# A change to a kernel

A Trainium2 kernel in raw Bass. Each change is traced through the code before it is run; then its result is given, and at the end why.

## The inputs

From the reference program:

~~~python
kernel_name = 'mk_conv_seq_d4_conv_nchw128_r2_a26876'
~~~

The reference program's inputs, by name, type and shape:

~~~text
x: float32 [4, 64, 32, 32]
L0_conv_w1: float32 [64, 64]
L0_conv_b1: float32 [64]
L0_conv_w2: float32 [64, 64]
L0_conv_b2: float32 [64]
L0_conv_w3: float32 [64, 64]
L0_conv_b3: float32 [64]
L0_conv_wd1: float32 [64, 64]
L0_conv_bd1: float32 [64]
L0_conv_wd2: float32 [64, 64]
L0_conv_bd2: float32 [64]
L0_conv_alpha: float32 []
L1_conv_w1: float32 [64, 64, 3, 3]
L1_conv_alpha1: float32 [1]
L1_conv_gamma1: float32 [64]
L1_conv_beta1: float32 [64]
L1_conv_w2: float32 [64, 64, 3, 3]
L1_conv_alpha2: float32 [1]
L1_conv_gamma2: float32 [64]
L1_conv_beta2: float32 [64]
L2_conv_w1: float32 [64, 64, 3, 3]
L2_conv_w2: float32 [64, 64, 3, 3]
L2_conv_gamma1: float32 [64]
L2_conv_beta1: float32 [64]
L2_conv_mean1: float32 [64]
L2_conv_var1: float32 [64]
L2_conv_gamma2: float32 [64]
L2_conv_beta2: float32 [64]
L2_conv_mean2: float32 [64]
L2_conv_var2: float32 [64]
L3_conv_w1: float32 [16, 64]
L3_conv_g1: float32 [16]
L3_conv_b1: float32 [16]
L3_conv_x_min: float32 [16, 4]
L3_conv_x_max: float32 [16, 4]
L3_conv_y_min: float32 [16, 4]
L3_conv_y_max: float32 [16, 4]
L3_conv_g2: float32 [64]
L3_conv_b2: float32 [64]
~~~

## The kernel

This version passes the check below. Parts that the changes do not touch are left out, as marked.

~~~python
from contextlib import ExitStack
import concourse.bass as bass
from concourse import mybir
F32 = mybir.dt.float32
BF16 = mybir.dt.bfloat16
F32R = mybir.dt.float32r
ALU = mybir.AluOpType
ACT = mybir.ActivationFunctionType
AX = mybir.AxisListType
NB, C, H, W = 4, 64, 32, 32
S2 = W // 2
HW = H * W
HALF = H * S2
JT = HW // 128
PITCH = S2 + 1
PAD = 1 + (H + 2) * PITCH + 1
OC, BOX = 16, 4
EPS = 1e-5
MAGIC = 12582912.0
QN, QP = -4.0, 3.0
LEVELS = 15.0
PIECES = 8
LSQ_G = float((C * C * 9 * QP) ** -0.5)
# ... lines 24 to 26 left out
P_COLS = 326
K_ID, K_SWAP, K_SUM8, K_AVGQ, K_IR, K_IR1, K_JW, K_JW1, K_MASK, K_PART, K_EPS = (
    0, 128, 256, 384, 512, 544, 576, 608, 640, 644, 652)
K_MAGIC = 653
K_COLS = 654
HEAD = 6
WA_COLS = 640 + HEAD
NA, NBW = 384, 192
WARM = 7
RELU_DVE = (15,)
SUM_POOL = (0, 1, 2, 3)
D_AFTER = 3
H_BANK, HT_BANK, AVG_BANK = 6, 4, 5
HT_BANKS = (4, 5)
F_BANKS = (6, 6, 4, 4, 5, 2, 0, 7)
F_AVG_BANK = 1
BANKS = ((6, 4, 5, 0), (7, 1, 2, 3))
def c_after(b):
    return 5
def b_after(b):
    return 1 if b == 0 else 0
def attention_uses():
    uses = [("C", 0), ("B", 0)]
    for b in range(NB):
        for t in range(JT):
            uses.append(("S", b * JT + t))
            if b == 0 and t == 1:
                uses.append(("D", 0))
            if b + 1 < NB and t in (b_after(b), c_after(b), D_AFTER):
                uses.append(({b_after(b): "B", c_after(b): "C", D_AFTER: "D"}[t], b + 1))
    return uses
def build(nc, x, wa, wconv, par, cst, out):
    uses = attention_uses()
    by_act, by_dve = [], []
    for n, (kind, _) in enumerate(uses):
        by_act.append((by_act[-1] if by_act else 0) + (kind != "D"))
        by_dve.append((by_dve[-1] if by_dve else 0) + (kind == "D"))
    act_after = {u: by_act[n] for n, u in enumerate(uses)}
    slot_of = {u: n % 3 for n, u in enumerate(uses)}
    with ExitStack() as ctx:
        def sb(name, shape, dt=F32):
            return ctx.enter_context(nc.sbuf_tensor(name, [128] + shape, dt))
        def sem(name):
            return ctx.enter_context(nc.semaphore(name))
        def sems(name, n):
            return [sem(f"{name}{i}") for i in range(n)]
        parm = sb("parm", [P_COLS])
        consts = sb("consts", [K_COLS])
# ... lines 75 to 100 left out
        lsq_sq, lsq_gain, bn_std, bn_rstd, bn_mg = (sb(n, [2]) for n in (
            "lsq_sq", "lsq_gain", "bn_std", "bn_rstd", "bn_mg"))
        bn_a = sb("bn_a", [2])
        bn_b = sb("bn_b", [2])
        hst = sb("hst", [6])
        hmv = sb("hmv", [2])
# ... lines 107 to 117 left out
        def sa(name, shape, dt=F32):
            return att.enter_context(nc.sbuf_tensor(name, [128] + shape, dt))
# ... lines 120 to 135 left out
        cols_blk = sb("cols_blk", [C, NB, W])
        y2 = sb("y2", [NB, HALF])
        y3 = sb("y3", [NB, HALF])
        tmp = sb("tmp", [NB, HALF])
        tmpo = sb("tmpo", [NB, HALF])
        x15 = sb("x15", [NB, HALF])
# ... lines 142 to 146 left out
        xf, fo, ts = (box_t[:, i, :].rearrange("q (o n) -> q o n", o=OC) for i in range(3))
        ps = ctx.enter_context(nc.psum_tensor("ps", [128, 8, 512], F32))
        def slot(u):
            n = slot_of[u]
            return ps[:, 2 * n:2 * n + 2, :].rearrange("q a n -> q (a n)")
        y_of = (y1, y2, y3)
        def block_copy(q, half, copy):
            rows, m = slice(32 * q, 32 * q + 32), 32 * q + 16 * half
            return copy(hblk[rows, :, m:m + 16],
                        ps[rows, HT_BANKS[half], 256 * half:256 * half + 256].rearrange("q (m o) -> q o m", o=OC))
        def image(part, b, kh=1, ds=0, q=slice(0, 128)):
            first = 1 + PITCH * kh + ds
            return img[q, part, b, first:first + H * PITCH].rearrange("q (r s) -> q r s", s=PITCH)[:, :, 0:S2]
        def head(p):
            return wbc[:, 256 + p:257 + p]
        def as_rows(t):
            return t.rearrange("q (r s) -> q r s", s=S2)
        x_in = sems("x_in", NB)
        par_in, wa_in, cst_in, wconv_in = (sem(n) for n in ("par_in", "wa_in", "cst_in", "wconv_in"))
        w_sum, w_fold, w_val, biases = (sem(n) for n in ("w_sum", "w_fold", "w_val", "biases"))
        warm_zero, b_first = sem("warm_zero"), sem("b_first")
        wdd_in, edge_sum, edge_clip = sem("wdd_in"), sem("edge_sum"), sem("edge_clip")
        act_step, d_done = sem("act_step"), sem("d_done")
        bc_ready, d_ready, s_ready = sem("bc_ready"), sem("d_ready"), sem("s_ready")
        max_ready, rz_ready, dz_ready, pv_done = sem("max_ready"), sem("rz_ready"), sem("dz_ready"), sem("pv_done")
        gen = sems("gen", 3)
        hi_done, lo_done, sides_done = sem("hi_done"), sem("lo_done"), sem("sides_done")
        conv_done = sems("conv_done", 4)
        wq_ready = sems("wq_ready", 4)
        wq_zero, borders_zero, hblk_zero = (sem(n) for n in ("wq_zero", "borders_zero", "hblk_zero"))
        tanh_done, wmax_part, wmax_done = sem("tanh_done"), sem("wmax_part"), sem("wmax_done")
        rows_ready, cols_ready, cols_placed = sem("rows_ready"), sem("cols_ready"), sem("cols_placed")
        wp_ready, id_ready = sem("wp_ready"), sem("id_ready")
        ev_var, ev_sqrt, ev_ready = sem("ev_var"), sem("ev_sqrt"), sem("ev_ready")
        bn_stat, bn_own, bn_other, bn_var, bn_sqrt, bn_ready = (sems(n, 2) for n in (
            "bn_stat", "bn_own", "bn_other", "bn_var", "bn_sqrt", "bn_ready"))
        sum_ready = sem("sum_ready")
        q_relu, q_int, q_ready = sem("q_relu"), sem("q_int"), sem("q_ready")
        x15_ready, xi_ready, xi_up = sem("x15_ready"), sem("xi_ready"), sem("xi_up")
        h_raw, h_stat, h_all, h_var, h_sqrt, h_ab, h_ready = (sem(n) for n in (
            "h_raw", "h_stat", "h_all", "h_var", "h_sqrt", "h_ab", "h_ready"))
        tr_ready, hblk_act, hblk_dve = sem("tr_ready"), sem("hblk_act"), sem("hblk_dve")
        t_ready, ts_act, f_ready = sem("t_ready"), sem("ts_act"), sem("f_ready")
        xt_ready, xf_ready = sem("xt_ready"), sem("xf_ready")
        f_stat, f_avg, f_dev_done, f_sqr, f_vavg, f_var, f_sqrt, f_bias, f_scale, f_add = (sem(n) for n in (
            "f_stat", "f_avg", "f_dev_done", "f_sqr", "f_vavg", "f_var", "f_sqrt", "f_bias", "f_scale", "f_add"))
        f_lin, f_sum, f_out, f_out_pool = sem("f_lin"), sem("f_sum"), sem("f_out"), sem("f_out_pool")
        chain = sem("dve_chain")
        pchain = sem("pool_chain")
        stored, f_out_dve = sem("stored"), sem("f_out_dve")
        warm = spin[:]
        block = ctx.enter_context(nc.Block())
        @block.sync
        def _(sp):
            sp.dma_start(xd[:, 0, :], x[:, 0:HALF]).then_inc(x_in[0], 16)
            sp.wait_ge(wa_in, 16)
# ... lines 203 to 222 left out
        def _(pe):
            mm = nc.tensor.matmul
            pe.wait_ge(warm_zero, 1)
            def keep_warm(n):
                for _ in range(n):
                    mm(ps[:, 6, :], warm[:, 0:128], warm, start=True, stop=True)
            keep_warm(WARM)
            def wait_slot(n):
                if n >= 3:
                    if uses[n - 3][0] == "D":
                        pe.wait_ge(d_done, by_dve[n - 3])
                    else:
                        pe.wait_ge(act_step, by_act[n - 3])
                        if n == 4:
                            pe.wait_ge(b_first, 2)
            def project(n, kind, b):
# ... lines 239 to 241 left out
                if kind == "C":
                    if b >= 2:
                        pe.wait_ge(gen[0], b - 1)
                    for p in range(2):
                        q, across = slice(64 * p, 64 * p + 64), slice(64 - 64 * p, 128 - 64 * p)
# ... lines 247 to 250 left out
                    last.then_inc(bc_ready, 1)
                    return
                if kind == "D" and b == 0:
                    pe.wait_ge(w_val, 1)
                if kind == "D":
# ... lines 256 to 260 left out
                    last.then_inc(d_ready, 1)
                    return
                for p in range(2):
                    q = slice(64 * p, 64 * p + 64)
                    last = mm(o[:, 512 * p:512 * p + 512], wbc[q, 0:128], xd[q, b, :], start=True, stop=True)
                last.then_inc(bc_ready, 1)
            def scores(n, g):
# ... lines 268 to 273 left out
                elif g == JT // 2:
                    pe.wait_ge(act_step, 2)
                elif g > 0 and t == 0:
                    pe.wait_ge(act_step, act_after[("B", b)])
                    pe.wait_ge(act_step, act_after[("C", b)])
# ... lines 279 to 286 left out
            def values(g):
                b, t = divmod(g, JT)
                y = ps[:, 6 + b % 2, :]
                if g == 0:
                    mm(y, wds[:], xd[:, b, :], start=True, stop=False)
                pe.wait_ge(dz_ready, g + 1)
                for p in range(2):
                    last = mm(y[64 * p:64 * p + 64, :], dz[:, g % 4, :], probs[:, g % 3, 512 * p:512 * p + 512],
                              start=False, stop=t == JT - 1)
                last.then_inc(pv_done, 1)
            pe.wait_ge(wa_in, 16)
            for n, (kind, i) in enumerate(uses):
                if kind == "S":
                    scores(n, i)
                    if i == 1:
                        pe.wait_ge(w_sum, 2)
                        mm(ps[:, 7, 0:64], wdd[0:64, 0:128], wds[0:64, 0:64], start=True, stop=True)
                        mm(ps[:, 7, 64:128], b3b[0:64, :], wds[0:64, 0:64], start=True, stop=True).then_inc(w_fold, 1)
                    if i % 2 and i >= 3:
                        values(i - 3)
                        values(i - 2)
                else:
                    project(n, kind, i)
            def arrived(k, b, part):
                if k == 3:
                    pe.wait_ge(q_ready, b + 1)
                else:
                    pe.wait_ge((hi_done, lo_done)[part], NB * k + b + 1)
            def main_taps(k, b, part, begin=True, stop=False):
                arrived(k, b, part)
                for kh in range(3):
                    last = mm(ps[:, BANKS[k % 2][b], :], wq[:, k, kh, :], image(part, b, kh),
                              start=begin and part == kh == 0, stop=stop and kh == 2)
                if stop:
                    last.then_inc(conv_done[k], 1)
            def side_taps(k, even, odd, begin=False, stop=False, stops=None):
                n, down = (3, 0) if k < 2 else (2, 1)
                last = (1 if k < 3 else 0, n - 1)
                for part in range(last[0] + 1):
                    for a in range(n):
                        ends = stops or ((even, odd) if stop else ())
                        end = (part, a) == last
                        o = mm(ps[:, BANKS[k % 2][odd], :], wq[64:128, k, 3 + a, :],
                               image(part, odd, a + down, -1, slice(64, 128)),
                               start=begin and part == a == 0, stop=end and odd in ends)
                        e = mm(ps[:, BANKS[k % 2][even], :], wq[0:64, k, 3 + a, :],
                               image(part, even, a, 1, slice(0, 64)), start=False, stop=end and even in ends)
                for i, last_tap in ((odd, o), (even, e)):
                    last_tap.then_inc(conv_done[k] if i in ends else sides_done, 1)
            swaps = [0]
            def swap_images():
                swaps[0] += 2
                pe.wait_ge(sides_done, swaps[0])
            def swap_image():
                swaps[0] += 1
                pe.wait_ge(sides_done, swaps[0])
            def convolve(k, b, begin=True):
                main_taps(k, b, 0, begin)
                if k < 3:
                    main_taps(k, b, 1, begin)
            def finish(k):
                side_taps(k, 0, 1)
                arrived(k, 3, 0)
                arrived(k, 3, 1)
                side_taps(k, 2, 3, begin=True)
                swap_images()
                side_taps(k, 1, 0, stop=True)
                swap_images()
                side_taps(k, 3, 2, stops=(2,))
                swap_image()
                main_taps(k, 3, 0, begin=False)
                main_taps(k, 3, 1, begin=False, stop=True)
            def keep_busy(n, bank):
                for _ in range(n):
                    mm(ps[:, bank, :], ident_bf[:], spin[:], start=True, stop=True)
            def average(k):
                spare = BANKS[1 - k][3]
                keep_busy(4, spare)
                pe.wait_ge(bn_stat[k], NB)
                mm(ps[:, BANKS[1 - k][1], 0:6 * NB], consts[:, K_SWAP:K_SWAP + 128],
                   st[:, k].rearrange("q b n -> q (b n)"), start=True, stop=True).then_inc(bn_other[k], 1)
                keep_busy((8, 11)[k], spare)
            pe.wait_ge(wq_ready[0], 5)
            pe.wait_ge(borders_zero, 3)
            pe.wait_ge(id_ready, 1)
            pe.wait_ge(gen[0], NB - 1)
            main_taps(0, 0, 0)
            main_taps(0, 0, 1)
            values(NB * JT - 2)
            pe.wait_ge(act_step, act_after[("S", NB * JT - 3)])
            main_taps(0, 1, 0)
            main_taps(0, 1, 1)
            values(NB * JT - 1)
            convolve(0, 2)
            pe.wait_ge(act_step, act_after[("S", NB * JT - 2)])
            finish(0)
            average(0)
            pe.wait_ge(wq_ready[1], 5)
            for b in range(NB - 1):
                convolve(1, b)
            finish(1)
            average(1)
            pe.wait_ge(wq_ready[2], 7)
            for b in range(NB - 1):
                convolve(2, b)
            finish(2)
            pe.wait_ge(wq_ready[3], 7)
            convolve(3, 0)
            convolve(3, 1)
            side_taps(3, 0, 1)
            swap_images()
            side_taps(3, 1, 0, stop=True)
            convolve(3, 2)
            arrived(3, 3, 0)
            side_taps(3, 2, 3, begin=True)
            swap_images()
            side_taps(3, 3, 2, stops=(2,))
            swap_image()
            main_taps(3, 3, 0, begin=False, stop=True)
            pe.wait_ge(wp_ready, 1)
            pe.wait_ge(id_ready, 1)
            def residual(b, s):
                col = xi[:, b, :].rearrange("q (r s) -> q r s", s=S2)[:, :, s]
                pick = ident_bf[:].rearrange("q (p o x) -> q p o x", p=2, x=BOX)
                for x_ in range(BOX):
                    last = mm(ps[32 * x_:32 * x_ + 32, BANKS[1][b], 32 * s:32 * s + 32], col, pick[:, :, :, x_],
                              start=True, stop=True)
                return last
            def bottleneck(*images):
                pe.wait_ge(xi_ready, images[-1] + 1)
                for i in range(3):
                    for b in images:
                        last = mm(ps[32 * b:32 * b + 32, H_BANK, :], wp[:, i, :], xi[:, b, :],
                                  start=i == 0, stop=i == 2)
                return last
            def residuals(b, h):
                pe.wait_ge(xi_ready, b + 1)
                for s in range(8 * h, 8 * h + 8):
                    last = residual(b, s)
                last.then_inc(xt_ready, 1)
# ... lines 427 to 430 left out
            residuals(1, 0)
            keep_busy(2, BANKS[0][3])
            pe.wait_ge(h_stat, 1)
            mm(ps[:, AVG_BANK, 0:48], consts[:, K_SUM8:K_SUM8 + 128], h_parts[:].rearrange("q i n -> q (i n)"),
               start=True, stop=True).then_inc(h_all, 1)
            residuals(1, 1)
            keep_busy(2, BANKS[0][3])
            residuals(2, 0)
            keep_busy(1, BANKS[0][3])
            for sq in range(4):
                if sq % 2 == 0:
# ... lines 442 to 453 left out
            def box_rows(g):
                pe.wait_ge(xf_ready, g + 1)
                for o in range(4 * g, 4 * g + 4):
                    last = mm(ps[:, BANKS[1][g], 128 * (o % 4):128 * (o % 4) + 128], hblk[:, o, :], rows_w[:, o, :],
                              start=True, stop=True)
                last.then_inc(t_ready, 1)
            def box_columns(g):
                pe.wait_ge(ts_act, g + 1)
                for o in range(4 * g, 4 * g + 4):
                    for x_ in range(BOX):
                        last = mm(ps[32 * x_:32 * x_ + 32, F_BANKS[o // 2], 128 * (o % 4):128 * (o % 4) + 128],
                                  ts[:, o, 32 * x_:32 * x_ + 32],
                                  cols_blk[:, BOX * o + x_].rearrange("q b j -> q (b j)"), start=True, stop=True)
                    if o % 2:
                        last.then_inc(f_ready, 1)
            def final_means(h):
                pe.wait_ge(f_stat, h + 1)
                mm(ps[:, F_AVG_BANK, 0:48], consts[:, K_AVGQ:K_AVGQ + 128],
                   st2[:, 8 * h:8 * h + 8, :].rearrange("q o n -> q (o n)"), start=True, stop=True).then_inc(f_avg, 1)
            def final_variances(h):
                pe.wait_ge(f_sqr, h + 1)
                mm(ps[:, F_AVG_BANK, 64:80], consts[:, K_AVGQ:K_AVGQ + 128],
                   f_sq[:, 8 * h:8 * h + 8, :].rearrange("q o n -> q (o n)"), start=True, stop=False)
                mm(ps[:, F_AVG_BANK, 64:80], consts[:, K_AVGQ:K_AVGQ + 128],
                   st2[:, 8 * h:8 * h + 8, 2:6:3], start=False, stop=True).then_inc(f_vavg, 1)
# ... lines 479 to 491 left out
        def _(act):
            act.dma_start(wbc[:], wa[:, 0:256 + HEAD]).then_inc(wa_in, 16)
            def run(o, i, f, **kw):
                return nc.scalar.activation(o, i, f, **kw)
            def b_out(b):
                act.wait_ge(bc_ready, 2 * b + 1)
                run(b32[:, b % 2, :], slot(("B", b)), ACT.Identity, bias=head(P_B1)).then_inc(act_step, 1)
            def c_out(b):
                act.wait_ge(bc_ready, 2 * b + 2)
                run(c32[:, b % 2, :], slot(("C", b))[:, 0:HALF], ACT.Identity, bias=nb2[:], scale=-1.0)\
                    .then_inc(act_step, 1)
            def exponentials(g):
                act.wait_ge(max_ready, g + 1)
                if g >= 3:
                    act.wait_ge(pv_done, g - 2)
                run(probs[:, g % 3, :], slot(("S", g)), ACT.Exp, bias=nmax[:, g:g + 1], scale=-1.0,
                    accum_out=zsum[:, g:g + 1]).then_inc(act_step, 1)
            def image_out(k, b, src, func, **kw):
                run(image(0, b), as_rows(src), func, **kw).then_inc(hi_done, 1)
                run(y_of[k][:, b, :], src, func, **kw).then_inc(gen[k], 1)
            def block0_out(b):
                act.wait_ge(pv_done, JT * (b + 1))
                image_out(0, b, ps[:, 6 + b % 2, :], ACT.Identity, bias=bd[:])
            act.wait_ge(warm_zero, 1)
            run(zsum[:, 0:1], warm[:, 0:1], ACT.Exp)
            act.wait_ge(biases, 2)
            act.wait_ge(bc_ready, 1)
            run(c32[:, 0, :], slot(("C", 0))[:, 0:HALF], ACT.Identity, bias=nb2[:], scale=-1.0).then_inc(act_step, 1)
            act.wait_ge(bc_ready, 2)
            run(b32[:, 0, HALF:HW], slot(("B", 0))[:, HALF:HW], ACT.Identity, bias=head(P_B1))\
                .then_inc(act_step, 1)
            for kind, i in uses:
                if kind != "S":
                    continue
                b, t = divmod(i, JT)
                exponentials(i)
                if b + 1 < NB:
                    if t == b_after(b):
                        b_out(b + 1)
                    if t == c_after(b):
                        c_out(b + 1)
                if t == 3 and b >= 1:
                    block0_out(b - 1)
                if i in (18, 20):
                    k = 2 if i == 18 else 3
                    act.wait_ge(wconv_in, 16)
                    run(wraw[:, k, 0:512], wraw[:, k, 0:512], ACT.Tanh).then_inc(tanh_done, 1)
            block0_out(NB - 1)
            act.wait_ge(ev_var, 1)
            run(ev_rstd[:], ev_var_r[:], ACT.Sqrt).then_inc(ev_sqrt, 1)
            act.wait_ge(cst_in, 16)
            act.wait_ge(bn_var[0], 1)
            run(bn_std[:, 0:1], mv[:, 0, 1:2], ACT.Sqrt, bias=consts[:, K_EPS:K_EPS + 1], scale=lsq_sq[:, 0:1]).then_inc(bn_sqrt[0], 1)
            act.wait_ge(bn_ready[0], 2)
            for b in range(NB):
                image_out(1, b, ps[:, BANKS[0][b], :], ACT.Relu, bias=bn_b[:, 0:1], scale=bn_a[:, 0:1])
            act.wait_ge(cols_ready, PIECES)
            for b in range(NB):
                run(cols_blk[:, :, b, :], box_t[:, 2, :].rearrange("q (k j) -> q k j", j=W), ACT.Copy,
                    scale=consts[:, K_MASK + b:K_MASK + b + 1]).then_inc(cols_placed, 1)
            act.wait_ge(bn_var[1], 1)
            run(bn_std[:, 1:2], mv[:, 1, 1:2], ACT.Sqrt, bias=consts[:, K_EPS:K_EPS + 1], scale=lsq_sq[:, 1:2]).then_inc(bn_sqrt[1], 1)
            act.wait_ge(bn_ready[1], 2)
            act.wait_ge(ev_ready, 1)
            def inner(b):
                act.wait_ge(conv_done[2], b + 1)
                act.wait_ge(gen[2], b + 1)
                run(tmp[:, b, :], ps[:, BANKS[0][b], :], ACT.Relu, bias=ev_bias[:, 0:1], scale=ev_scale[:, 0:1])\
                    .then_inc(q_relu, 1)
            def outer_out(b):
                act.wait_ge(sum_ready, b + 1)
                image_out(2, b, tmp[:, b, :], ACT.Relu, bias=bn_b[:, 1:2])
            def outer_clip(b):
                act.wait_ge(xi_up, b + 1)
                run(xi[:, b, :], tmpo[:, b, :], ACT.Relu, bias=consts[:, K_MAGIC:K_MAGIC + 1]).then_inc(xi_ready, 1)
            for b in range(NB):
                outer_out(b)
            for b in range(NB):
                inner(b)
            for b in range(NB - 1):
                outer_clip(b)
            def x_out(b):
                act.wait_ge(xt_ready, 2 * (b + 1))
                run(xf[:, :, 32 * b:32 * b + 32], ps[:, BANKS[1][b], :].rearrange("q (j o) -> q o j", o=OC), ACT.Copy,
                    scale=1.0 / LEVELS).then_inc(xf_ready, 1)
            def rows_out(g):
                act.wait_ge(t_ready, g + 1)
                run(ts[:, 4 * g:4 * g + 4, :].rearrange("q o n -> q (o n)"), ps[:, BANKS[1][g], :], ACT.Copy)\
                    .then_inc(ts_act, 1)
            act.wait_ge(rows_ready, PIECES)
            x_out(0)
            act.wait_ge(h_var, 1)
            run(h_std[:], hmv[:, 1:2], ACT.Sqrt, bias=consts[:, K_EPS:K_EPS + 1], scale=LEVELS ** -2).then_inc(h_sqrt, 1)
            act.wait_ge(h_ab, 2)
            for half in range(2):
                s_ = slice(8 * half, 8 * half + 8)
                run(hs[:].rearrange("q (s r) -> q s r", r=H)[:, s_, :],
                    ps[:, H_BANK, :].rearrange("q (r s) -> q s r", s=S2)[:, s_, :],
                    ACT.Relu, bias=h_b[:], scale=h_a[:]).then_inc(h_ready, 1)
            act.wait_ge(hblk_zero, 1)
            for half in range(2):
                act.wait_ge(tr_ready, half + 1)
                for q in range(2):
                    block_copy(q, half, lambda o, i: run(o, i, ACT.Copy)).then_inc(hblk_act, 1)
            x_out(1)
            rows_out(0)
# ... lines 598 to 602 left out
            def final_sqrt(h):
                act.wait_ge(f_var, h + 1)
                run(f_std[:, 8 * h:8 * h + 8], f_v[:, 8 * h:8 * h + 8], ACT.Sqrt, bias=consts[:, K_EPS:K_EPS + 1],
                    scale=1.0 / 64).then_inc(f_sqrt, 1)
            act.wait_ge(cst_in, 16)
            final_sqrt(0)
            act.wait_ge(f_scale, 1)
            act.wait_ge(f_bias, 1)
            for o in SUM_POOL:
                run(fo[:, o, :], ps[:, F_BANKS[o // 2], 128 * (o % 4):128 * (o % 4) + 128], ACT.Identity,
                    bias=f_b[:, o:o + 1], scale=f_a[:, o:o + 1]).then_inc(f_lin, 1)
            def final_relu(o):
                act.wait_ge(f_add, o + 1 - len(SUM_POOL))
                run(fo[:, o, :], fo[:, o, :], ACT.Relu, bias=f_b[:, o:o + 1]).then_inc(f_out, 1)
            final_sqrt(1)
            final_relu(4)
# ... lines 619 to 626 left out
        def _(dve):
            V = nc.vector
            links = [0]
            def link(ins):
                links[0] += 1
                ins.then_inc(chain, 1)
                dve.wait_ge(chain, links[0])
# ... lines 634 to 639 left out
            dve.wait_ge(wa_in, 16)
            V.tensor_scalar(nb2[:], head(P_B2), -1.0, None, ALU.mult).then_inc(biases, 1)
            V.tensor_tensor(bd[:], head(P_BD1), head(P_BD2), ALU.add).then_inc(biases, 1)
            V.tensor_copy(b3b[:], head(P_B3).to_broadcast([128, 128])).then_inc(w_sum, 1)
            def first_half_of_b():
                dve.wait_ge(bc_ready, 2)
                for cols in (slice(0, 128), slice(128, HALF)):
                    V.tensor_scalar(b32[:, 0, cols], slot(("B", 0))[:, cols], head(P_B1), None, ALU.add)\
                        .then_inc(b_first, 1)
            def value_weights():
                dve.wait_ge(w_fold, 1)
                alpha = head(P_ALPHA)
                V.tensor_scalar(wval[:], ps[:, 7, 0:64], alpha, None, ALU.mult).then_inc(w_val, 1)
                link(V.tensor_scalar(brow[:], ps[:, 7, 64:128], alpha, None, ALU.mult))
            def d_out(b):
                dve.wait_ge(d_ready, b + 1)
                if b >= 2:
                    dve.wait_ge(dz_ready, JT * (b - 1))
                both = slot(("D", b)).rearrange("q (p n) -> q p n", p=2)[:, :, 0:256]
                V.tensor_tensor(d32[:, b % 2].rearrange("q (p t) c -> q p t c", p=2),
                                both.rearrange("q p (t c) -> q p t c", c=C),
                                brow[:].unsqueeze(1).unsqueeze(1).to_broadcast([128, 2, JT // 2, C]), ALU.add)\
                    .then_inc(d_done, 1)
            def normalise(g):
                b, t = divmod(g, JT)
                dve.wait_ge(act_step, act_after[("S", g)])
                V.reciprocal(rz[:, g:g + 1], zsum[:, g:g + 1]).then_inc(rz_ready, 1)
                dve.wait_ge(rz_ready, g + 1)
                if t == 0:
                    dve.wait_ge(d_done, b + 1)
                if g >= 4:
                    dve.wait_ge(pv_done, g - 3)
                V.tensor_scalar(dz[:, g % 4, :], d32[:, b % 2, t, :], rz[:, g:g + 1], None, ALU.mult)\
                    .then_inc(dz_ready, 1)
            def low_part(k, b):
                dve.wait_ge(hi_done, NB * k + b + 1)
                dve.wait_ge(gen[k], b + 1)
                V.tensor_tensor(image(1, b), as_rows(y_of[k][:, b, :]), image(0, b).bitcast(F32), ALU.subtract)\
                    .then_inc(lo_done, 1)
            def place_b(k, src, nbw):
                for half in range(2):
                    q = slice(64 * half, 64 * half + 64)
                    o = slice(64 * (1 - half), 64 * (1 - half) + 64)
                    yield wq[q, k, 3:3 + nbw, o], src[q, NA:NA + 64 * nbw].rearrange("q (a n) -> q a n", n=64)
            def lsq_parts():
                dve.wait_ge(par_in, 16)
                la = parm[:, P_LA:P_LA + 2]
                link(V.tensor_scalar(lsq_t[:], la, LSQ_G, None, ALU.mult))
                link(V.tensor_tensor(lsq[:], la, lsq_t[:], ALU.subtract))
            def lsq_scale():
                link(V.tensor_tensor(lsq[:], lsq_t[:], lsq[:], ALU.add))
                link(V.reciprocal(lsq_r[:], lsq[:]))
            def lsq_gains():
                link(V.tensor_tensor(lsq_sq[:], lsq[:], lsq[:], ALU.mult))
                link(V.tensor_tensor(lsq_gain[:], lsq[:], parm[:, P_L1G:P_L1G + 2], ALU.mult))
            def inner_variances():
                link(V.tensor_scalar(ev_add[:], parm[:, P_L2V:P_L2V + 2], EPS, None, ALU.add))
                V.reciprocal(ev_var_r[:], ev_add[:]).then_inc(ev_var, 1)
            def lsq_clip(k):
                dve.wait_ge(wconv_in, 16)
                link(V.tensor_scalar(wtmp[:, k, :], wraw[:, k, :], lsq_r[:, k:k + 1], QP, ALU.mult, ALU.min))
            def lsq_round(k):
                w = wtmp[:, k, :]
                link(V.tensor_scalar(w, w, QN, MAGIC, ALU.max, ALU.add))
            def lsq_main(k):
                dve.wait_ge(wq_zero, 1)
                V.tensor_scalar(wq[:, k, 0:3, :], wtmp[:, k, 0:NA].rearrange("q (a n) -> q a n", n=128), MAGIC, None,
                                ALU.subtract).then_inc(wq_ready[k], 3)
            def lsq_side(k):
                for o, i in place_b(k, wtmp[:, k, :], 3):
                    V.tensor_scalar(o, i, MAGIC, None, ALU.subtract).then_inc(wq_ready[k], 1)
            def tanh_max(k):
                dve.wait_ge(tanh_done, k - 1)
                V.tensor_reduce(wmax[:, k - 2:k - 1], wraw[:, k, 0:NA], AX.X, ALU.max, apply_absolute_value=True)\
                    .then_inc(wmax_part, 1)
            def tanh_scale():
                dve.wait_ge(wmax_done, 1)
                link(V.tensor_scalar(wden[:], wmax_all[:], 2.0, None, ALU.mult))
                link(V.reciprocal(wden[:], wden[:]))
            def tanh_weights(k):
                n = NA + 128
                w = wtmp[:, k - 2, 0:n]
                dve.wait_ge(wq_ready[k - 2], 5)
                link(V.tensor_scalar(w, wraw[:, k, 0:n], wden[:, k - 2:k - 1], 0.5, ALU.mult, ALU.add))
                link(V.tensor_scalar(w, w, LEVELS, MAGIC, ALU.mult, ALU.add))
                V.tensor_scalar(wq[:, k, 0:3, :], w[:, 0:NA].rearrange("q (a n) -> q a n", n=128), MAGIC,
                                LEVELS / 2, ALU.subtract, ALU.subtract).then_inc(wq_ready[k], 3)
                for o, i in place_b(k, w, 2):
                    V.tensor_scalar(o, i, MAGIC, LEVELS / 2, ALU.subtract, ALU.subtract).then_inc(wq_ready[k], 1)
                dve.wait_ge(wq_ready[k], 5)
                V.memset(wq[0:64, k, 0, 64:128].bitcast(F32), 0.0).then_inc(wq_ready[k], 1)
                V.memset(wq[64:128, k, 2, 0:64].bitcast(F32), 0.0).then_inc(wq_ready[k], 1)
            first_half_of_b()
            dve.wait_ge(wdd_in, 16)
            V.tensor_tensor(wds[:], wdd[:, 128:256], wdd[:, 256:384], ALU.add).then_inc(w_sum, 1)
            for kind, i in uses:
                if kind == "D" and i >= 1:
                    d_out(i)
                if kind != "S":
# ... lines 739 to 741 left out
                V.tensor_reduce(nmax[:, i:i + 1], slot(("S", i)), AX.X, ALU.min).then_inc(max_ready, 1)
# ... lines 743 to 748 left out
                if b >= 1:
                    if t == 7:
                        low_part(0, b - 1)
                if i == 5:
                    lsq_parts()
# ... lines 754 to 771 left out
            normalise(NB * JT - 1)
            low_part(0, NB - 1)
            lsq_clip(1)
            lsq_round(1)
            lsq_main(1)
            lsq_side(1)
            def normalisation(k):
                c = slice(k, k + 1)
                both = ps[:, BANKS[1 - k][1]:BANKS[1 - k][2] + 1, 0:6 * NB]
                V.tensor_copy(both[:, 1, :], st[:, k].rearrange("q b n -> q (b n)")).then_inc(bn_own[k], 1)
                dve.wait_ge(bn_own[k], 1)
                dve.wait_ge(bn_other[k], 1)
                V.bn_aggr(mv[:, k, :], both).then_inc(bn_var[k], 1)
                dve.wait_ge(bn_var[k], 1)
                link(V.scalar_tensor_tensor(bn_mg[:, c], mv[:, k, 0:1], -1.0, lsq_gain[:, c], ALU.mult, ALU.mult))
                dve.wait_ge(bn_sqrt[k], 1)
                link(V.reciprocal(bn_rstd[:, c], bn_std[:, c]))
                V.tensor_tensor(bn_a[:, c], bn_rstd[:, c], lsq_gain[:, c], ALU.mult).then_inc(bn_ready[k], 1)
                V.scalar_tensor_tensor(bn_b[:, c], bn_mg[:, c], bn_rstd[:, c], parm[:, P_L1B + k:P_L1B + k + 1],
                                       ALU.mult, ALU.add).then_inc(bn_ready[k], 1)
                dve.wait_ge(bn_ready[k], 2)
            def inner_normalisation():
                eg, eb, em = (parm[:, p:p + 2] for p in (P_L2G, P_L2B, P_L2M))
                dve.wait_ge(ev_sqrt, 1)
                link(V.tensor_tensor(ev_gain[:], ev_rstd[:], eg, ALU.mult))
                link(V.tensor_tensor(ev_shift[:], em, ev_gain[:], ALU.mult))
                link(V.tensor_tensor(ev_add[:], eb, ev_shift[:], ALU.subtract))
                link(V.tensor_scalar(ev_bias[:], ev_add[:], LEVELS, None, ALU.mult))
                link(V.tensor_scalar(ev_scale[:, 0:1], ev_gain[:, 0:1], 2.0, None, ALU.mult))
                V.tensor_scalar(ev_scale[:, 1:2], ev_gain[:, 1:2], 2.0 / LEVELS, None, ALU.mult).then_inc(ev_ready, 1)
                dve.wait_ge(ev_ready, 1)
            def link_stats(k, b):
                dve.wait_ge(conv_done[k], b + 1)
                V.bn_stats(st[:, k, b, :], ps[:, BANKS[k][b], :]).then_inc(bn_stat[k], 1)
                dve.wait_ge(bn_stat[k], b + 1)
            for b in range(NB - 1):
                link_stats(0, b)
            link_stats(0, 3)
            normalisation(0)
            for b in range(NB):
                low_part(1, b)
            tanh_weights(2)
            tanh_weights(3)
            inner_normalisation()
            for b in range(NB):
                link_stats(1, b)
            normalisation(1)
            def add_residual(b):
                V.scalar_tensor_tensor(tmp[:, b, :], ps[:, BANKS[1][b], :], bn_a[:, 1:2], y1[:, b, :],
                                       ALU.mult, ALU.add).then_inc(sum_ready, 1)
            def round_inner(b):
                v = tmp[:, b, :]
                dve.wait_ge(q_relu, b + 1)
                V.tensor_scalar(q_in[:, b % 2, :], v, MAGIC, MAGIC, ALU.add, ALU.subtract).then_inc(q_int, 1)
                dve.wait_ge(q_int, b + 1)
                V.tensor_scalar(image(0, b), as_rows(q_in[:, b % 2, :]), LEVELS, None, ALU.min).then_inc(q_ready, 1)
            def outer(b):
                v = tmpo[:, b, :]
                dve.wait_ge(conv_done[3], b + 1)
                dve.wait_ge(x15_ready, b + 1)
                link(V.scalar_tensor_tensor(v, ps[:, BANKS[1][b], :], ev_scale[:, 1:2], x15[:, b, :],
                                            ALU.mult, ALU.add))
                if b < NB - 1:
                    V.tensor_scalar(v, v, MAGIC, MAGIC + LEVELS, ALU.add, ALU.min).then_inc(xi_up, 1)
                    return
                link(V.tensor_scalar(xi[:, b, :], v, MAGIC, MAGIC, ALU.add, ALU.subtract))
                dve.wait_ge(xi_ready, b)
                V.tensor_scalar(xi[:, b, :], xi[:, b, :], 0.0, LEVELS, ALU.max, ALU.min).then_inc(xi_ready, 1)
            add_residual(0)
            add_residual(1)
            add_residual(2)
            low_part(2, 0)
            add_residual(3)
            low_part(2, 1)
            low_part(2, 2)
            low_part(2, 3)
            for b in range(NB):
                round_inner(b)
# ... lines 850 to 853 left out
            V.tensor_tensor(h_parts[:], hst[:].unsqueeze(1).to_broadcast([128, 8, 6]),
                            consts[:, K_PART:K_PART + 8].unsqueeze(2).to_broadcast([128, 8, 6]), ALU.mult)\
                .then_inc(h_stat, 1)
            link(V.tensor_scalar(h_gain[:], parm[:, P_G1:P_G1 + 1], 1.0 / LEVELS, None, ALU.mult))
            dve.wait_ge(h_all, 1)
            V.bn_aggr(hmv[:], ps[:, AVG_BANK, 0:48]).then_inc(h_var, 1)
# ... lines 860 to 863 left out
            V.tensor_tensor(h_a[:], h_rstd[:], h_gain[:], ALU.mult).then_inc(h_ab, 1)
            V.scalar_tensor_tensor(h_b[:], h_mg[:], h_rstd[:], parm[:, P_BT1:P_BT1 + 1], ALU.mult, ALU.add)\
                .then_inc(h_ab, 1)
            dve.wait_ge(hblk_zero, 1)
# ... lines 868 to 871 left out
            def box(o):
                return ps[:, F_BANKS[o // 2], 128 * (o % 4):128 * (o % 4) + 128]
            def final_stats(o):
                dve.wait_ge(f_ready, o // 2 + 1 if o >= 8 else 2 * (o // 4) + 2)
                return V.bn_stats(st2[:, o, :], box(o))
            def eight(h):
                return slice(8 * h, 8 * h + 8)
            def both(h, first, n=3):
                return ps[:, F_AVG_BANK, first:first + 8 * n].rearrange("q (o n) -> q o n", n=n)
            def final_deviations(h):
                c = eight(h)
                dve.wait_ge(f_avg, h + 1)
                dve.wait_ge(f_stat, h + 1)
                link(V.tensor_reduce(f_mean[:, c], both(h, 0, 6)[:, :, 1:5:3], AX.X, ALU.add))
                V.tensor_tensor(f_dev[:, c], st2[:, c, 1:5:3], f_mean[:, c].unsqueeze(2).to_broadcast([128, 8, 2]),
                                ALU.subtract).then_inc(f_dev_done, 1)
                dve.wait_ge(f_dev_done, h + 1)
                V.scalar_tensor_tensor(f_sq[:, c], f_dev[:, c], 64.0, f_dev[:, c], ALU.mult, ALU.mult)\
                    .then_inc(f_sqr, 1)
            def final_variance(h):
                dve.wait_ge(f_vavg, h + 1)
                V.tensor_reduce(f_v[:, eight(h)], both(h, 64, 2), AX.X, ALU.add).then_inc(f_var, 1)
            def final_scale(h):
                c, p = eight(h), slice(P_G2 + 8 * h, P_G2 + 8 * h + 8)
                dve.wait_ge(f_sqrt, h + 1)
                link(V.reciprocal(f_rstd[:, c], f_std[:, c]))
                V.tensor_tensor(f_a[:, c], f_rstd[:, c], parm[:, p], ALU.mult).then_inc(f_scale, 1)
                dve.wait_ge(f_scale, h + 1)
            def final_shift(h):
                c, p = eight(h), slice(P_BT2 + 8 * h, P_BT2 + 8 * h + 8)
                link(V.tensor_tensor(f_mg[:, c], f_mean[:, c], f_a[:, c], ALU.mult))
                V.tensor_tensor(f_b[:, c], parm[:, p], f_mg[:, c], ALU.subtract).then_inc(f_bias, 1)
            def final_sum(o):
                V.scalar_tensor_tensor(fo[:, o, :], box(o), f_a[:, o:o + 1], xf[:, o, :], ALU.mult, ALU.add)\
                    .then_inc(f_add, 1)
            def final_relu(o):
                dve.wait_ge(f_bias, 2)
                dve.wait_ge(f_add, o + 1 - len(SUM_POOL))
                V.tensor_scalar(fo[:, o, :], fo[:, o, :], f_b[:, o:o + 1], 0.0, ALU.add, ALU.max)\
                    .then_inc(f_out_dve, 1)
            for o in range(8):
# ... lines 913 to 936 left out
        def _(pool):
            G = nc.gpsimd
            links = [0]
            def link(ins):
                links[0] += 1
                ins.then_inc(pchain, 1)
                pool.wait_ge(pchain, links[0])
# ... lines 944 to 948 left out
            def pieces(t):
                n = C * W // PIECES
                return [t[:, n * p:n * (p + 1)] for p in range(PIECES)]
            def edge(i, offset, table):
                n = C // PIECES
                for p in range(PIECES):
                    G.tensor_tensor(edge_buf[i][:, n * W * p:n * W * (p + 1)].rearrange("q (k j) -> q k j", j=W),
                                    parm[:, offset + n * p:offset + n * (p + 1)].unsqueeze(2).to_broadcast([128, n, W]),
                                    consts[:, table:table + W].unsqueeze(1).to_broadcast([128, n, W]), ALU.add)\
                        .then_inc(edge_sum, 1)
                pool.wait_ge(edge_sum, PIECES * (i + 1))
                for v in pieces(edge_buf[i]):
                    G.tensor_scalar(v, v, 1.0, 0.0, ALU.min, ALU.max).then_inc(edge_clip, 1)
            pool.wait_ge(par_in, 16)
            w1 = parm[:, P_W1:P_W1 + OC]
# ... lines 964 to 976 left out
            for hi, lo in zip(pieces(edge_buf[2]), pieces(edge_buf[3])):
                G.tensor_tensor(lo, hi, lo, ALU.subtract).then_inc(cols_ready, 1)
            for hi, lo in zip(pieces(edge_buf[0]), pieces(edge_buf[1])):
                G.tensor_tensor(hi, hi, lo, ALU.subtract).then_inc(rows_ready, 1)
            pool.wait_ge(wmax_part, 2)
            G.partition_all_reduce(wmax_all[:], wmax[:], 128, bass.bass_isa.ReduceOp.max).then_inc(wmax_done, 1)
            pool.wait_ge(wmax_done, 1)
            pool.wait_ge(pv_done, NB * JT)
# ... lines 985 to 987 left out
            for b in range(NB):
                pool.wait_ge(gen[2], b + 1)
                G.tensor_scalar(x15[:, b, :], y3[:, b, :], LEVELS, ev_bias[:, 1:2], ALU.mult, ALU.add)\
                    .then_inc(x15_ready, 1)
            def pool_sum(o):
                pool.wait_ge(f_lin, SUM_POOL.index(o) + 1)
                G.tensor_tensor(fo[:, o, :], fo[:, o, :], xf[:, o, :], ALU.add).then_inc(f_sum, 1)
                pool.wait_ge(f_sum, SUM_POOL.index(o) + 1)
                G.tensor_scalar(fo[:, o, :], fo[:, o, :], 0.0, None, ALU.max).then_inc(f_out_pool, 1)
            pool.wait_ge(xf_ready, NB)
            for o in SUM_POOL:
# ... lines 999 to 1019 left out
def kernel(**inputs):
# ... lines 1021 to 1025 left out
    def twice(m, axis=0):
        return np.concatenate([m, m], axis=axis)
    l0 = {n: a["L0_conv_" + n] for n in ("w1", "w2", "w3", "wd1", "wd2")}
    def diagonal(m):
        z = np.zeros_like(m)
        return np.concatenate([np.concatenate([m, z], axis=1), np.concatenate([z, m], axis=1)])
    def column(v, n=1):
        return np.tile(np.ravel(v), n)[:, None]
# ... lines 1034 to 1037 left out
    def taps(w, picks):
        t = w.transpose(1, 2, 3, 0)
        return np.concatenate([np.concatenate([t[:, kh, kw, :] for kh, kw in picks[p]], axis=1) for p in range(2)])
# ... lines 1041 to 1046 left out
    def everywhere(v):
        return np.broadcast_to(np.ravel(v)[None], (128, np.size(v)))
# ... lines 1049 to 1061 left out
    args = [nc.dram_tensor(n, v.shape, mybir.dt.from_np(v.dtype), kind="ExternalInput").ap() for n, v in sent.items()]
    args.append(nc.dram_tensor("out", (128, OC * 128), F32, kind="ExternalOutput").ap())
# ... lines 1064 to 1068 left out
~~~

## The check

Each version is built for the chip and then run in the instruction-level simulator with its race detector on. The run must end, and the outputs must be finite and agree with the reference within bounds. A version can fail by a data race, a semaphore race, a deadlock, NaN or inf, wrong values, a read of memory that it has not written, or a refusal by the build. The simulator fills memory that was never written with NaN and refuses most reads of bytes that still belong to an earlier tile. The race detector takes semaphore waits and drains, with what follows from them, as order. Queue order serves between TensorE's matmuls and transposes, except in the row-tile case below; on another engine it does not order a compute instruction's write after an earlier compute instruction's read, whatever the distance. It also counts as data races, when nothing orders them, two engines on one PSUM bank and 32-partition quadrant, reads included; two matmuls from different row tiles of one tiling mode into one bank and quadrant; and two Pool instructions in which different Q7 cores both read or both write the same 16 partitions, the cores being counted from each operand's start partition. A wait on an engine's compute instruction covers its earlier compute instructions. Most reads of SBUF or PSUM bytes last written under another tensor's name are refused, padding included.

## Change 1, to the kernel above

~~~diff
--- before.py
+++ after.py
@@ -544,7 +544,8 @@
             run(bn_std[:, 0:1], mv[:, 0, 1:2], ACT.Sqrt, bias=consts[:, K_EPS:K_EPS + 1], scale=lsq_sq[:, 0:1]).then_inc(bn_sqrt[0], 1)
             act.wait_ge(bn_ready[0], 2)
             for b in range(NB):
-                image_out(1, b, ps[:, BANKS[0][b], :], ACT.Relu, bias=bn_b[:, 0:1], scale=bn_a[:, 0:1])
+                run(image(0, b), as_rows(ps[:, BANKS[0][b], :]), ACT.Relu, bias=bn_b[:, 0:1], scale=bn_a[:, 0:1])\
+                    .then_inc(hi_done, 1)
             act.wait_ge(cols_ready, PIECES)
             for b in range(NB):
                 run(cols_blk[:, :, b, :], box_t[:, 2, :].rearrange("q (k j) -> q k j", j=W), ACT.Copy,
@@ -808,8 +809,14 @@
                 link_stats(0, b)
             link_stats(0, 3)
             normalisation(0)
+            def low_part_of_sum(b):
+                v = tmp[:, b, :]
+                link(V.tensor_scalar(v, ps[:, BANKS[0][b], :], bn_a[:, 0:1], bn_b[:, 0:1], ALU.mult, ALU.add))
+                dve.wait_ge(hi_done, NB + b + 1)
+                V.scalar_tensor_tensor(image(1, b), as_rows(v), 0.0, image(0, b).bitcast(F32), ALU.max, ALU.subtract)\
+                    .then_inc(lo_done, 1)
             for b in range(NB):
-                low_part(1, b)
+                low_part_of_sum(b)
             tanh_weights(2)
             tanh_weights(3)
             inner_normalisation()
~~~

### Trace

1. The diff by hunk.
 - Hunk 1 (ScalarE, layer 1): `image_out(1, b, ...)` becomes one `run(image(0, b), as_rows(ps[:, BANKS[0][b], :]), ACT.Relu, ...)` incrementing `hi_done`. The write of `y_of[1]` (`y2`) and the increment of `gen[1]` go.
 - Hunk 2 (VectorE): `low_part_of_sum(b)` is new. It reads `ps[:, BANKS[0][b], :]`, `bn_a`, `bn_b`; writes `tmp[:, b, :]`; links on `chain`; waits `hi_done`; writes `image(1, b)`; increments `lo_done`.
 - Hunk 2, call: `low_part(1, b)` becomes `low_part_of_sum(b)`. The banks are 6, 4, 5, 0 for b = 0..3.

2. Does anything still wait for `gen[1]` or read `y2`? In the printed lines `gen[k]` is waited on in `low_part`, now called with k = 0 and k = 2. The other waits name `gen[0]` and `gen[2]`. `add_residual` reads `y1` and `x15` reads `y3`. No printed consumer of `y2` remains, so no printed wait starves.

3. Counts. `hi_done` rises to 4 in layer 0 and still by one per image in layer 1. The new `wait_ge(hi_done, NB + b + 1)` asks for 5, 6, 7, 8, the same values as `low_part(1, b)` asked. `lo_done` reaches 5..8 as `arrived(1, b, 1)` needs. `link` increments `links[0]` together with the semaphore, so `chain` stays consistent. No hang arises here.

4. Values. The image high part is relu(bn_a·p + bn_b) rounded to the image's type. The VectorE forms v = bn_a·p + bn_b, then max(v, 0) − high. This is the same residue as before, up to fp32 rounding. `as_rows(v)` is 32 by 16, matching `image(1, b)`. Each VectorE instruction has at most one PSUM tensor input, and the second has two SBUF inputs starting at partition 0. The scalars are both `[128, 1]` fp32. Nothing here is illegal by the Trainium skill.

5. `tmp` before its usual use. `tmp[:, b, :]` is written whole by the new `tensor_scalar` under its own name before the read, with `link` between them. Later `add_residual(b)` overwrites it. Between lie the read in `scalar_tensor_tensor`, its `lo_done` increment, the TensorE waits on `lo_done` and then `conv_done[1]`, which `link_stats(1, b)` waits for. That orders the write after the read. Whether other buffers share these bytes is in left-out lines.

6. Banks against TensorE. While layer 1 convolves, `BANKS[1]` = 7, 1, 2, 3 are written. Banks 6, 4, 5, 0 are written again for k = 2, whose first matmul on image b waits `hi_done` at 9 + b, produced by `outer_out` after both engines' layer 1 reads are finished. The `keep_busy` of `average(0)` uses `BANKS[1][3]` = 3, and that of `average(1)` uses `BANKS[0][3]` = 0, issued after `finish(1)`, which waited for `lo_done` 8. That closes too.

7. Is ScalarE's read of a bank ordered against the new VectorE read of it? ScalarE does `act.wait_ge(bn_ready[0], 2)` and then, for b = 0, reads `ps[:, 6, :]` on all 128 partitions. VectorE ends `normalisation(0)` with `dve.wait_ge(bn_ready[k], 2)` and at once issues `V.tensor_scalar(v, ps[:, BANKS[0][b], :], ...)`, which also reads bank 6 on all partitions. Both are released by the same value of `bn_ready[0]`.
 The wait `dve.wait_ge(hi_done, NB + b + 1)` comes only after that `tensor_scalar`. In the other direction ScalarE waits on nothing VectorE does after `bn_ready`. So the two reads are unordered.
 For b = 1, VectorE has waited `hi_done` 5, which covers ScalarE's image 0, yet both then read bank 4: ScalarE's second read follows its first without a wait, and VectorE's read needs only 5. For b = 3, VectorE has seen 7 and both may read bank 0. All four pairs are unordered.

8. Does read against read matter? The Trainium skill's PSUM page states that a ScalarE read with a VectorE read on one bank and 32-partition quadrant raises `PSUM_COLLISION`, and that colliding readers mostly get wrong data. The check counts this as a data race, reads included. The replaced `low_part` read only SBUF (`y2` and the image), so the old layout kept VectorE off the bank here.

9. Weighing. Counts, operands, initialisation of `tmp` and TensorE bank reuse close on the printed lines. The unordered pair on bank 6, repeated on 4, 5 and 0, has no wait in either direction and does not depend on left-out lines. The forecast is a failure by a PSUM bank race between ScalarE and VectorE at the first image of layer 1.

Verdict before the run: it fails with a data race (chance of passing: 4 in 100).

### Result

The version failed with a data race.

~~~text
PsumBankConflict: PSUM bank conflict (core 0): Activation READ(ps) and the earlier DVE READ(ps) both use PSUM bank 6, partitions 0-31, and nothing orders them: the earlier instruction is DVE instruction #149 and engine Activation is only synchronized with DVE instructions through #148.
Prior Instruction I-1659 : DVE TensorScalarPtr wait:S[bn_ready0]>=2 out=[dt.float32@tmp_set:[[2048, 128], [1, 512]]] in=[dt.float32@ps_set+3072:[[4096, 128], [1, 512]], dt.float32@bn_a_set:[[2, 128], [1, 1]], dt.float32@bn_b_set:[[2, 128], [1, 1]]] op0=AluOpType.mult reverse0=False op1=AluOpType.add reverse1=False apply_transpose=False is_tensor_scalar_addr=False is_scalar_tensor_tensor=False is_tensor_tensor_scan=False negate_second_output=False  update:S[dve_chain]++1
Current Instruction I-1220 : ACT Activation wait:S[bn_ready0]>=2 out=[dt.float32r@img_set+18:[[4640, 128], [17, 32], [1, 16]]] in=[dt.float32@ps_set+3072:[[4096, 128], [1, 512]], dt.float32@bn_b_set:[[2, 128], [1, 1]], dt.float32@bn_a_set:[[2, 128], [1, 1]], 0] func=ActivationFunctionType.Relu  update:S[hi_done]++1
~~~

## Trying a fix

Step 7 found this fault: DVE I-1659 reads bank 6 into `tmp` and Activation I-1220 reads it, both after `bn_ready0` reaches 2. A repair must place the wait on `hi_done` before `tensor_scalar`; in the loop that covers all four banks.

~~~diff
--- before.py
+++ after.py
@@ -812,6 +812,6 @@
             def low_part_of_sum(b):
                 v = tmp[:, b, :]
+                dve.wait_ge(hi_done, NB + b + 1)
                 link(V.tensor_scalar(v, ps[:, BANKS[0][b], :], bn_a[:, 0:1], bn_b[:, 0:1], ALU.mult, ALU.add))
-                dve.wait_ge(hi_done, NB + b + 1)
                 V.scalar_tensor_tensor(image(1, b), as_rows(v), 0.0, image(0, b).bitcast(F32), ALU.max, ALU.subtract)\
                     .then_inc(lo_done, 1)
~~~

Counts 5 to 8 each cover ScalarE's only layer 1 read of the bank that VectorE reads next, and ScalarE's following reads use other banks. ScalarE's four writes need nothing from VectorE after `bn_ready`, so the earlier wait cannot deadlock, and no count changes. The remaining risk is the new early use of `tmp`, whose bytes may be shared with a buffer in left-out lines; likely those uses have ended. A pass is expected. Chance of passing: 90 in 100.

The patched version passed the check.

The run confirms that waiting first satisfies the check; the patched version was not run on a chip. It cures the fault: each bank's ScalarE read ends before VectorE's starts. It gives up overlap of the two engines on one image, not the direct PSUM read. With the order of change 1 kept, ScalarE could instead wait on VectorE's `tensor_scalar`, so "must" in the text before the patch was too strong. In the forecast, "likely those uses have ended" was a guess at left-out lines.

## Why change 1 failed

The deciding rule stands in the stated check and on the Trainium skill's PSUM page: two engines on one bank and quadrant conflict, reads included. In the original kernel `low_part` read `y2` and the image from SBUF, so only ScalarE read these banks at that point.

A run on a chip would be at risk: the page measured such read pairs raising an error and mostly returning wrong data. This kernel on a chip was not run.

The trace in hindsight. The forecast was right, and step 7 decided it. The message names only the pair on bank 6; the pairs on banks 4, 5 and 0 follow from the code, and no run shows them singly.

Step 6 is incomplete: `average(1)` also writes bank 4, and `normalisation(1)` writes bank 5, both behind that completed layer 1 input. Step 5 left buffer sharing with `tmp` to left-out lines. The patched version keeps that use of `tmp` and passed, so the check found no fault there.

To carry over. When a change makes an engine access PSUM directly in place of an SBUF copy, check that waits, or what follows from them, order its access against every other engine's access to the same bank and quadrant, even if both only read.
